# A change to a kernel

A Trainium2 kernel in raw Bass for eight cores. Each change is traced through the code before it is run; then its result is given, and at the end why.

## The inputs

From the reference program:

~~~python
kernel_name = 'mk_conv_attn_hybrid_d2_conv_nchw512_59d656'
~~~

The reference program's inputs, by name, type and shape, before any split over the cores:

~~~text
x: float32 [8, 512, 32, 32]
L0_conv_gn_w: float32 [512]
L0_conv_gn_b: float32 [512]
L0_conv_w_qkv: float32 [1536, 512]
L0_conv_b_qkv: float32 [1536]
L0_conv_w_proj: float32 [512, 512]
L0_conv_b_proj: float32 [512]
L1_attn_W_qkv: float32 [1536, 512]
L1_attn_b_qkv: float32 [1536]
L1_attn_W_out: float32 [512, 512]
L1_attn_b_out: float32 [512]
L1_ffn_qidx: int32 [512, 512]
L1_ffn_scales: float32 [4096]
L1_ffn_W: float32 [512, 512]
~~~

## The kernel

This version passes the check below. Parts that the changes do not touch are left out, as marked.

~~~python
from contextlib import ExitStack
import concourse.bass as bass
import numpy as np
from concourse import mybir
F32 = mybir.dt.float32
F32R = mybir.dt.float32r
I32 = mybir.dt.int32
ALU = mybir.AluOpType
ACT = mybir.ActivationFunctionType
AX_X = mybir.AxisListType.X
CORES = 8
P = 128
C, L = 512, 1024
CH = C // P
HEADS = 8
HD = C // HEADS
PAIRS = HEADS // 2
HALF = 512
SC = L // P
UNITS = PAIRS * SC
# ... lines 21 to 24 left out
HI, LO = 0, 1
ALL_PASSES = (0, 1, 2)
SPLITS = ((HI, HI), (LO, HI), (HI, LO))
Q_SCALE = HD ** -0.5
# ... lines 29 to 32 left out
QK_ORDER = [("K", 0, 0), ("Q", 0, 0), ("Q", 0, 1), ("K", 0, 1)]
QK_ORDER += [(kind, pair, half) for pair in range(1, PAIRS) for kind in ("Q", "K") for half in range(2)]
FIRST, SECOND, WHOLE = (0, 1), (2, 3), (0, 1, 2, 3)
DUOS = UNITS // 2
PROLOGUE = QK_ORDER[:4]
FILL = {
    0: ([("V", 0)], [("V", 1)]),
    1: ([("V", 2), ("Q", 1, 0)], [("V", 3)]),
    2: ([("V", 4), ("Q", 1, 1)], [("V", 5)]),
    3: ([("V", 6), ("K", 1, 0)], [("V", 7)]),
}
for _n, _tile in enumerate(QK_ORDER[7:]):
# ... lines 45 to 51 left out
for _duo in range(DUOS):
    _first, _second = FILL.get(_duo, ([], []))
    for _k in (2 * _duo - 1, 2 * _duo):
        _pair = max(_k, 0) // SC
        if _k == 2 * _duo - 1:
            _free = pv_banks(1 - _pair % 2)
            if _k % SC == SC - 1:
# ... lines 59 to 62 left out
        if _k >= 0 and _k % SC == 0:
# ... lines 64 to 69 left out
    earlier = [t for t, bank in BANK_USERS[:n] if bank == BANK[user]]
    return earlier[-1] if earlier else None
def tiles_of(kind, duo, place):
    return [t for t in FILL.get(duo, ([], []))[place] if (t[0] == "V") == (kind == "V") and t[0] != "W"]
# ... lines 74 to 76 left out
NF4_SLOPE = tuple(float(np.float32(NF4[first + 1] - NF4[first])) for first, _ in NF4_LINES)
# ... lines 78 to 84 left out
        at = 2 * (k - NF4_FIRST_UNIT)
        return range(at, at + 2)
    at = NF4_EARLY + k - NF4_THIN_UNIT
# ... lines 88 to 90 left out
        at = 2 * (k - NF4_FIRST_UNIT - 1) - 1
# ... lines 92 to 94 left out
    at = NF4_EARLY + k - NF4_THIN_UNIT - 1
# ... lines 96 to 98 left out
W_SUM = {k: (n // 3, n % 3 + 1) for n, k in enumerate((15, 17, 18, 22, 23, 25))}
# ... lines 100 to 102 left out
MAIN = ([("H", j) for j in range(8)] + [("K", n) for n in range(SC)] + [("V", n) for n in range(SC)]
        + [("WF", 0), ("WF", 1)] + [("M", p) for p in range(PAIRS)] + [("WF", 2), ("WF", 3)]
        + [("A", c) for c in range(CH)] + [("O", j) for j in range(8)] + [("Y", j) for j in range(8)])
MAIN_BANK = {t: n % 4 for n, t in enumerate(MAIN)}
WO_HEADS = (0, 2, 3, 1, 4, 6, 7, 5)
DEEP = 3
LAST_PARTS = (slice(0, HALF // 2), slice(HALF // 2, HALF))
# ... lines 110 to 112 left out
def program(nc, x, w_qk, w_v, w_proj, b_v0, vectors0, group_mean,
            w_kv, w_q, w_out, w_ffn, qidx, scales, b_k1, b_v1, vectors1, consts, out):
    with ExitStack() as ctx:
        def sem(name):
            return ctx.enter_context(nc.semaphore(name))
# ... lines 118 to 120 left out
        def place(name, at, shape, dt=F32):
# ... lines 122 to 126 left out
        wkv = place("wkv", 0, [P, 2, CH, 2 * C], F32R)
# ... lines 128 to 134 left out
        v1 = place("v1", 48, [P, 4, HEADS, HD + 1])
# ... lines 136 to 141 left out
        wp = place("wp", 80, [P, 2, CH, C], F32R)
# ... lines 143 to 147 left out
        qk_side = {"K": kk, "Q": qq}
        t_split = place("t_split", 96, [P, 2, CH, L], F32R)
        v_sb = place("v_sb", 128, [P, SC, C])
        raw_v = place("raw_v", 128, [P, CH, C])
        tok = place("tok", 128, [P, CH, L])
        probs = [place(f"probs{n}", at, [P, 2, L]) for n, at in enumerate((144, 152, 208))]
        ke = place("ke", 144, [P, SC, C])
# ... lines 155 to 159 left out
        a_sb = place("a_sb", 160, [P, 2, CH, L], F32R)
# ... lines 161 to 164 left out
        vs = place("vs", 216, [P, 2, 2, 2 * HD])
# ... lines 166 to 170 left out
        k_max_run = place("k_max_run", 199, [P, C])
# ... lines 172 to 178 left out
        cst = place("cst", 203.5, [P, 3, P])
        MEAN_OF, ONES, IDENT = range(3)
# ... lines 181 to 206 left out
        s_ps = [ctx.enter_context(nc.psum_tensor(f"scores{h}", [P, L], F32)) for h in range(2)]
        pv_ps = ctx.enter_context(nc.psum_tensor("pv_ps", [P, L], F32))
        fill_ps = [ctx.enter_context(nc.psum_tensor(f"fill{i}", [P, HALF], F32)) for i in range(2)]
        tile_ps = [fill_ps[0][:, :], fill_ps[1][:, :], pv_ps[:, 0:HALF], pv_ps[:, HALF:L]]
        main_ps = [fill_ps[0][:, :], fill_ps[1][:, :], s_ps[0][:, 0:HALF], s_ps[0][:, HALF:L]]
        rows_ps = s_ps[1][:, 0:HALF]
        last_ps = [main_ps[MAIN_BANK["Y", 7]][:, 0:HALF // 2], rows_ps[:, 0:HALF // 2]]
        var_ps = s_ps[1][:, HALF:HALF + 16].rearrange("p (j n) -> p j n", n=4)
        vec_ps = s_ps[1][:, HALF + 16:HALF + 32].rearrange("p (j n) -> p j n", n=4)
        ctx_ps = pv_ps[:, 0:PAIRS * (HD + 1)].rearrange("p (a n) -> p a n", n=HD + 1)
        kmax_ps = pv_ps[:, HALF:L]
        rstd_ps = [rows_ps, rows_ps, pv_ps[:, 0:HALF], pv_ps[:, HALF:L]]
        const_loaded, x_loaded, qk_loaded = sem("const_loaded"), [sem(f"x_loaded{i}") for i in range(CH)], [
            sem(f"qk_loaded{i}") for i in range(PAIRS)]
        wv_loaded, bv0_loaded, wp_loaded, const1_loaded = (sem(n) for n in (
            "wv_loaded", "bv0_loaded", "wp_loaded", "const1_loaded"))
        nf4_q_loaded, nf4_scale_loaded, wkv_loaded, rows1_loaded = (sem(n) for n in (
            "nf4_q_loaded", "nf4_scale_loaded", "wkv_loaded", "rows1_loaded"))
        res_loaded = [sem(f"res_loaded{i}") for i in range(CH)]
        wq_loaded, wffn_loaded, wo_loaded = sem("wq_loaded"), sem("wffn_loaded"), sem("wo_loaded")
        const_made, stats_done, gn_chain, gn_tile = sem("const_made"), sem("stats_done"), sem("gn_chain"), sem("gn_tile")
        gn_power, x_scaled, x_scaled_act, xn_hi = sem("gn_power"), sem("x_scaled"), sem("x_scaled_act"), sem("xn_hi")
        xn_lo, warm_set = sem("xn_lo"), sem("warm_set")
        qk_hi, qk_split, wv_hi, wv_split, wp_hi, wp_split = (sem(n) for n in (
            "wqk_hi", "wqk_split", "wv_hi", "wv_split", "wp_hi", "wp_split"))
        ready = {k: sem(f"{k}_tile_ready") for k in ("QK", "V", "W")}
        evacuated = {k: sem(f"{k}_tile_evacuated") for k in ("QK", "V", "W")}
        qk_tile_hi = sem("qk_tile_hi")
        scores_ready, max_ready, exp_done = ([sem(f"{n}{h}") for h in range(2)] for n in (
            "scores_ready", "max_ready", "exp_done"))
        max_joined, shift_ready, weight_ready, sums_weighed, sum_ready, factor_ready = (sem(n) for n in (
            "max_joined", "shift_ready", "weight_ready", "sums_weighed", "sum_ready", "factor_ready"))
        inv_ready, vs_ready, pv_done, a_raw, a_hi, a_done = (sem(n) for n in (
            "inv_ready", "vs_ready", "pv_done", "a_raw", "a_hi", "a_done"))
        a_last = sem("a_last")
        nf4_lined, nf4_folded, nf4_scaled, nf4_zero_set = (sem(n) for n in ("nf4_lined", "nf4_folded", "nf4_scaled", "nf4_zero_set"))
        w_summed, wkv_hi, wkv_split = (sem(n) for n in ("w_summed", "wkv_hi", "wkv_split"))
        made = {k: sem(f"l1_{k}_made") for k in ("H", "K", "V", "WF", "M", "A", "O", "Y")}
        left = {k: sem(f"l1_{k}_left_psum") for k in ("H", "K", "V", "WF", "M", "A", "O", "Y")}
        t_hi, t_lo, t2_ready, t2_hi, t2_lo = (sem(n) for n in ("t_hi", "t_lo", "t2_ready", "t2_hi", "t2_lo"))
        ob_parted, total_ready, mean_ready, centred, squared, sq_total_ready = (sem(n) for n in (
            "ob_parted", "total_ready", "mean_ready", "centred", "squared", "sq_total_ready"))
        var_ready, eps_added, rstd_ready, diag_ready, rows_ready, rows_copied = (sem(n) for n in (
            "var_ready", "eps_added", "rstd_ready", "diag_ready", "rows_ready", "rows_copied"))
        max_taken, max_turned, k_max_ready, k_diag_ready, k_max_rows, k_shifted, k_exp = (sem(n) for n in (
            "max_taken", "max_turned", "k_max_ready", "k_diag_ready", "k_max_rows", "k_shifted", "k_exp"))
        ones_set, ctx_cleared, ctx_made, k_inv_ready, ctx_done = (sem(n) for n in (
            "ones_set", "ctx_cleared", "ctx_made", "k_inv_ready", "ctx_done"))
        wq_summed, wq_centred, wl_summed, wl_centred, wl_hi, wl_split, wffn_hi, wffn_split, wo_hi, wo_split = (
            sem(n) for n in ("wq_summed", "wq_centred", "wl_summed", "wl_centred", "wl_hi", "wl_split",
# ... lines 257 to 262 stand in the diff
        scaled_ready, stored = sem("scaled_ready"), sem("stored")
        def cols(half):
            return slice(half * HALF, (half + 1) * HALF)
        def tile_count(t):
            if t[0] in "QK":
                return "QK", QK_ORDER.index(t) + 1
            return t[0], t[1] + 1
        def left_bank(user):
            if user[0] == "PV":
                return a_raw, 2 * user[1] + user[2] + 1
            kind, n = tile_count(user)
            return evacuated[kind], n * (CH if kind == "W" else 1)
        block = ctx.enter_context(nc.Block())
        @block.sync
        def _(sp):
            for i in range(2):
                sp.dma_start(x_in[:, i, :], x[i, :, :]).then_inc(x_loaded[i], 16)
            sp.dma_start(gmat[:, :], group_mean).then_inc(const_loaded, 16)
            sp.dma_start(bias0[:, :, :], vectors0).then_inc(const_loaded, 16)
            sp.dma_start(x_in[:, 2, :], x[2, :, :]).then_inc(x_loaded[2], 16)
            sp.dma_start(raw_qk[:, 0, :, :], w_qk[0, :, :, :]).then_inc(qk_loaded[0], 16)
            sp.dma_start(x_in[:, 3, :], x[3, :, :]).then_inc(x_loaded[3], 16)
            sp.dma_start(raw_v[:, :, :], w_v).then_inc(wv_loaded, 16)
# ... lines 286 to 288 left out
            sp.dma_start(cst[:, :, :], consts).then_inc(const1_loaded, 16)
# ... lines 290 to 304 left out
            sp.wait_ge(wkv_split, CH)
# ... lines 306 to 310 left out
            for j in range(8):
                o, half = j % CH, j // CH
                for n, part in enumerate(LAST_PARTS if j == 7 else [slice(0, HALF)]):
# ... lines 314 to 317 left out
        def _(pe):
            def split_product(out_ps, stationary, moving, steps=None, before_chunk=None):
                all_steps = [(c, a, m) for c in range(CH) for a, m in SPLITS]
                chunk = None
                for k in steps or range(len(all_steps)):
# ... lines 323 to 326 left out
                    mm = pe.matmul(out_ps, stationary(a, c), moving(m, c), start=(k == 0), stop=(k == len(all_steps) - 1))
                return mm
            def steps_of(chunks, passes=ALL_PASSES):
                return [len(SPLITS) * c + n for c in chunks for n in passes]
            def fill_tile(t, chunks, passes=ALL_PASSES):
                bank = tile_ps[BANK[t]]
                if 0 in chunks and 0 in passes and (before := bank_user_before(t)):
                    pe.wait_ge(*left_bank(before))
                steps = steps_of(chunks, passes)
# ... lines 336 to 340 left out
                if t[0] in "QK":
                    kind, pair, half = t
                    pe.wait_ge(qk_hi, 2 * pair + 2)
                    if 1 in passes:
                        pe.wait_ge(qk_split, 2 * pair + (1 if (kind == "Q") == (pair > 0) else 2))
                    n = 0 if kind == "Q" else P
                    mm = split_product(bank, lambda a, c: wqk[pair][:, a, c, n:n + P],
                                       lambda m, c: xn[:, m, c, cols(half)], steps, lambda c: input_ready(c, half))
                elif t[0] == "V":
                    s = t[1]
                    weights = wv_split if 2 in passes else wv_hi
                    mm = split_product(bank, lambda a, c: xn[:, a, c, s * P:(s + 1) * P], lambda m, c: wv[:, m, c, :], steps,
                                       lambda c: pe.wait_ge(weights, c + 1))
                else:
                    pe.wait_ge(w_summed, 3 * (t[1] + 1))
                    pe.wait_ge(const1_loaded, 32)
                    mm = pe.matmul(bank, cst[:, MEAN_OF, :], w_total[t[1]][:, :], start=True, stop=True)
                if CH - 1 in chunks and 2 in passes:
                    mm.then_inc(ready[tile_count(t)[0]], 1)
            def scores(k):
                pair, s = k // SC, k % SC
                if s % 4 == 0 and k > 0:
                    pe.wait_ge(evacuated["QK"], max(tile_count(("Q", pair, 1))[1], tile_count(("K", pair, s // 4))[1]))
                for half in range(2):
# ... lines 365 to 368 left out
                    for n, (a, m) in enumerate(SPLITS):
                        for h in range(2):
                            rows = slice(HD * h, HD * (h + 1))
                            mm = pe.matmul(s_ps[half][:, cols(h)], kk[rows, pair % 2, a, s * P:(s + 1) * P],
                                           qq[rows, pair % 2, m, cols(half)], start=(n == 0), stop=(n == len(SPLITS) - 1))
                    mm.then_inc(scores_ready[half], 1)
            def values(k):
                pair, s = k // SC, k % SC
                for half in range(2):
# ... lines 378 to 381 left out
                    for h in range(2):
                        mm = pe.matmul(tile_ps[bank][64 * h:64 * h + 64, :], vs[:, k % 2, half, h * HD:(h + 1) * HD],
                                       probs[k % DEEP][:, h, cols(half)], start=(s == 0), stop=(s == SC - 1))
                mm.then_inc(pv_done, 1)
            def main_bank(t):
                n = MAIN.index(t)
                if n >= 4:
                    kind, j = MAIN[n - 4]
                    pe.wait_ge(scaled_ready if kind == "Y" else left[kind], j + 1)
                return main_ps[MAIN_BANK[t]]
            def projection(j, chunks):
                o, half = j % CH, j // CH
                if 0 in chunks:
                    if j < 2:
                        last = [t for t, bank in BANK_USERS if bank == j][-1]
                        pe.wait_ge(*left_bank(last))
                    elif j < 4:
                        pe.wait_ge(exp_done[0], 2 * UNITS)
                    main_bank(("H", j))
                    pe.wait_ge(wp_split, CH)
                mm = split_product(main_ps[MAIN_BANK["H", j]], lambda a, c: wp[:, a, c, o * P:(o + 1) * P],
                                   lambda m, c: a_sb[:, m, c, cols(half)], [3 * c + n for c in chunks for n in range(3)],
                                   lambda c: pe.wait_ge(a_done, 2 * c + half + 1) if c < CH - 1 else pe.wait_ge(a_last, half + 1))
                if CH - 1 in chunks:
                    mm.then_inc(made["H"], 1)
# ... lines 407 to 451 left out
            for duo in range(DUOS):
                first, second = FILL.get(duo, ([], []))
                scores(2 * duo)
                for t in first:
                    if t == ("V", 0):
                        fill_tile(t, WHOLE, (0, 1))
                        fill_tile(t, WHOLE, (2,))
                    else:
                        fill_tile(t, WHOLE)
                for j, chunks in EARLY_H.get(duo, ()):
                    projection(j, chunks)
                scores(2 * duo + 1)
                for t in second:
                    fill_tile(t, WHOLE)
# ... lines 466 to 468 left out
            def mean(job):
                pe.wait_ge(total_ready, job + 1)
                if job == 0:
                    pe.wait_ge(exp_done[1], 2 * UNITS)
                elif job == 2:
                    pe.wait_ge(rows_copied, 2)
                else:
                    pe.wait_ge(centred, CH * job)
                pe.matmul(rows_ps, cst[:, MEAN_OF, :], totals[job % 2][:, :], start=True, stop=True).then_inc(mean_ready, 1)
            def variance(job):
                pe.wait_ge(sq_total_ready, job + 1)
                for n in range(4):
                    mm = pe.matmul(var_ps[:, job, n:n + 1], totals[job % 2][:, n * P:(n + 1) * P], cst[:, MEAN_OF, 0:1], start=True, stop=True)
                mm.then_inc(var_ready, 1)
            def rows_of_diagonal(out_ps):
                for part in (HI, LO):
                    mm = pe.matmul(out_ps, ones[:, :], diag[:, part, :, :].rearrange("p a n -> p (a n)"), start=(part == HI),
                                   stop=(part == LO))
                return mm
            def rstd_to_rows(job):
                pe.wait_ge(diag_ready, job + 1)
                if job == 0:
                    pe.wait_ge(centred, CH * 2)
                elif job == 1:
                    pe.wait_ge(rows_copied, job)
                if job == 0:
                    pe.wait_ge(ones_made, 1)
                rows_of_diagonal(rstd_ps[job]).then_inc(rows_ready, 1)
            def tokens_product(kind, n, chunks):
                bank = main_bank((kind, n)) if 0 in chunks else main_ps[MAIN_BANK[kind, n]]
                pe.wait_ge(t_lo, CH * (n // 4 + 1))
                if kind == "K" and n == 0:
                    pe.wait_ge(wkv_split, CH)
                at = 0 if kind == "K" else C
                mm = split_product(bank, lambda a, c: t_split[:, a, c, n * P:(n + 1) * P], lambda m, c: wkv[:, m, c, at:at + C],
                                   steps_of(chunks))
                if CH - 1 in chunks:
                    mm.then_inc(made[kind], 1)
            def context(n):
                pe.wait_ge(left["V"], n + 1)
                pe.wait_ge(k_exp, n + 1)
                for p in range(PAIRS):
                    for h in range(2):
                        d = (2 * p + h) * HD
                        mm = pe.matmul(ctx_ps[64 * h:64 * h + 64, p, :], ke[:, n, d:d + HD], v1[:, n % 4, 2 * p + h, :],
                                       start=(n == 0 and p == 0), stop=(n == SC - 1), skip_group_check=True)
                mm.then_inc(ctx_made, 1)
            def ffn_matrix(d):
                bank = main_bank(("WF", d))
# ... lines 518 to 520 left out
                split_product(bank, lambda a, m: wlora[:, a, m, d * P:(d + 1) * P], lambda b, m: wffn[:, b, m, :])\
                    .then_inc(made["WF"], 1)
            def context_matrices(g):
                upper, lower = slice(0, HD), slice(HD, P)
                first, second = 2 * g, 2 * g + 1
                banks = [main_bank(("M", p)) for p in (first, second)]
                pe.wait_ge(ctx_done, 1)
                pe.wait_ge(wq_centred, CH)
                for rows, p, to in ((upper, first, upper), (lower, first, lower), (upper, second, lower), (lower, second, upper)):
                    bank = banks[0 if rows is upper else 1]
                    mm = pe.matmul(bank[to], ctx_sb[rows, p, rows], wq[rows, p, :], start=True, stop=True)
                mm.then_inc(made["M"], 2)
            def query_bias():
                for p in range(PAIRS):
                    for h in range(2):
                        to = HD * (p % 2 if h == 0 else 1 - p % 2)
                        chunk = p // 2 * 2 + h
                        mm = pe.matmul(vec_ps[to:to + HD, 0, chunk:chunk + 1], ctx_sb[:, p, HD * h:HD * (h + 1)], bias1[:, BQ1, p:p + 1],
                                       start=True, stop=True)
                mm.then_inc(mb_made, 1)
            def output_bias():
                pe.wait_ge(ob_parted, PAIRS)
                for o in range(CH):
                    mm = pe.matmul(vec_ps[:, 1, o:o + 1], ob_parts[:, o * P:(o + 1) * P], cst[:, ONES, 0:1], start=True, stop=True)
                mm.then_inc(ob_made, 1)
            def attention_matrix(c):
                bank = main_bank(("A", c))
                if c == 0:
                    pe.wait_ge(wo_split, CH)
                split_product(bank, lambda a, p: m1[:, a, p, c * P:(c + 1) * P], lambda m, p: wo[:, m, p, :],
                              before_chunk=(lambda p: pe.wait_ge(left["M"], p + 1)) if c == 0 else None).then_inc(made["A"], 1)
            def attention_out(j, chunks):
                o, half = j % CH, j // CH
                bank = main_bank(("O", j)) if 0 in chunks else main_ps[MAIN_BANK["O", j]]
                mm = split_product(bank, lambda a, c: a_mat[:, a, c, o * P:(o + 1) * P], lambda m, c: t_split[:, m, c, cols(half)],
                                   steps_of(chunks), (lambda c: pe.wait_ge(left["A"], c + 1)) if j == 0 else None)
                if CH - 1 in chunks:
                    mm.then_inc(made["O"], 1)
            def ffn_out(j, chunks):
                o, half = j % CH, j // CH
                bank = main_bank(("Y", j)) if 0 in chunks else main_ps[MAIN_BANK["Y", j]]
                if j == 0:
                    pe.wait_ge(left["WF"], CH)
                if j < 7:
                    mm = split_product(bank, lambda a, c: wf[:, a, c, o * P:(o + 1) * P], lambda m, c: t2_split[:, m, c, cols(half)],
                                       steps_of(chunks), lambda c: pe.wait_ge(t2_lo, CH * half + c + 1))
                    if CH - 1 in chunks:
                        mm.then_inc(made["Y"], 1)
                else:
                    pe.wait_ge(centred, CH * 4)
# ... lines 571 to 613 stand in the diff
            query_bias()
            ffn_matrix(2)
            ffn_matrix(3)
            for c in range(CH):
                attention_matrix(c)
                if c == 1:
                    output_bias()
            for j in range(8):
                attention_out(j, FIRST)
                if j == 5:
                    mean(2)
                attention_out(j, SECOND)
            for j in range(7):
                ffn_out(j, early)
                if j == 4:
                    variance(3)
                ffn_out(j, [CH - 1])
                if j == 0:
                    variance(2)
                elif j == 1:
                    mean(3)
                elif j == 2:
                    rstd_to_rows(2)
                elif j == 5:
                    rstd_to_rows(3)
            ffn_out(7, WHOLE)
        @block.scalar
        def _(act):
# ... lines 642 to 646 left out
            def qk_tile(t):
                kind, pair, half = t
# ... lines 649 to 651 left out
                if pair > 1:
                    act.wait_ge(scores_ready[-1], SC * (pair - 1))
                add = bias0[:, BK, pair:pair + 1] if kind == "K" else bq_scaled[:, pair:pair + 1]
                nc.scalar.activation(qk_side[kind][:, pair % 2, HI, cols(half)], ps, ACT.Identity, bias=add).then_inc(qk_tile_hi, 1)
            def attention_hi(pair):
                act.wait_ge(pv_done, SC * (pair + 1))
# ... lines 658 to 663 left out
                else:
                    for half in range(2):
                        nc.scalar.activation(a_sb[:, HI, pair, cols(half)], pv_ps[:, cols(half)], ACT.Copy).then_inc(a_hi, 1)
            def attention_hi_of_raw(pair):
                if pair == 2:
                    act.wait_ge(nf4_lined, NF4_TOTAL)
                for half in range(2):
                    act.wait_ge(a_raw, 2 * pair + half + 1)
                    nc.scalar.activation(a_sb[:, HI, pair, cols(half)], a_whole[:, pair, cols(half)], ACT.Copy).then_inc(a_hi, 1)
# ... lines 673 to 713 left out
            for k in range(UNITS):
# ... lines 715 to 722 left out
                if k % SC == 1 and k > SC:
                    attention_hi(k // SC - 1)
                if k % SC == 2 and k > SC:
                    attention_hi_of_raw(k // SC - 1)
                if k in (0, 2, 4):
                    split_qk_weights(k // 2 + 1)
                elif k == 3:
                    act.wait_ge(wp_loaded, 16)
                    nc.scalar.activation(wp[:, HI, :, :], raw_p[:, :, :], ACT.Copy).then_inc(wp_hi, 1)
                for c in W_HI.get(k, ()):
                    act.wait_ge(ready["QK"], 16)
                    act.wait_ge(evacuated["W"], CH + c + 1)
                    nc.scalar.activation(wkv[:, HI, c, :], wkv_raw[:, c, :], ACT.Copy).then_inc(wkv_hi, 1)
            attention_hi(PAIRS - 1)
            def token_hi(j):
                o, half = j % CH, j // CH
                act.wait_ge(left["H"], j + 1)
                nc.scalar.activation(t_split[:, HI, o, cols(half)], tok[:, o, cols(half)], ACT.Copy).then_inc(t_hi, 1)
            def square(job, chunks=WHOLE):
# ... lines 742 to 748 left out
            def matrix_hi(kind, n, dst, signal):
                act.wait_ge(made[kind], n + 1)
                nc.scalar.activation(dst[:, HI, n, :], main_ps[MAIN_BANK[kind, n]], ACT.Copy).then_inc(signal, 1)
# ... lines 752 to 757 left out
            nc.scalar.activation(ones[:, :], cst[:, ONES, :], ACT.Copy).then_inc(ones_made, 1)
# ... lines 759 to 764 left out
            act.wait_ge(made["H"], 8)
# ... lines 766 to 775 left out
            for n in range(SC):
                act.wait_ge(k_shifted, n + 1)
                nc.scalar.activation(ke[:, n, :], ke[:, n, :], ACT.Exp).then_inc(k_exp, 1)
            act.wait_ge(made["V"], SC)
# ... lines 780 to 798 left out
            square(3, FIRST)
            copy_rows(2)
            square(3, SECOND)
            copy_rows(3)
        @block.vector
        def _(dve):
            def split_qk_weight(pair, n):
                dve.wait_ge(qk_hi, 2 * pair + n + 1)
                at = slice(n * P, (n + 1) * P)
# ... lines 808 to 813 left out
            def qk_tile(t):
                kind, pair, half = t
                dve.wait_ge(qk_tile_hi, QK_ORDER.index(t) + 1)
                ps = tile_ps[BANK[t]]
                side = qk_side[kind]
                add = bias0[:, BK, pair:pair + 1] if kind == "K" else bq_scaled[:, pair:pair + 1]
# ... lines 820 to 822 left out
            def v_tile(t):
                s = t[1]
                dve.wait_ge(ready["V"], s + 1)
# ... lines 826 to 828 left out
                nc.vector.tensor_tensor(v_sb[:, s, :], tile_ps[BANK[t]], bv0_rows[:, :], ALU.add)\
                    .then_inc(evacuated["V"], 1)
            def evacuate(tiles):
                for t in tiles:
                    if t[0] == "V":
                        v_tile(t)
                    elif t[0] in "QK":
# ... lines 836 to 848 left out
            def nf4_fold(step):
# ... lines 850 to 854 left out
                if j == PIECES - 1:
                    dve.wait_ge(nf4_folded, step)
                    if c == 0:
                        dve.wait_ge(ready["V"], SC)
# ... lines 859 to 861 left out
                first, part = NF4_LINES[j + 1]
                line = upper if j == 0 else nf4_line[:, NF4_SLOT[j + 1], :]
                dve.wait_ge(nf4_lined, PIECES * c + j + 2)
                if part == "B":
                    if j > 0:
                        dve.wait_ge(nf4_folded, step - 1)
                    before = nf4_zero[:, 0:1].to_broadcast([P, C]) if j == 0 else upper
                    ins = nc.vector.scalar_tensor_tensor(out=upper, in0=line, scalar=NF4[first], in1=before, op0=ALU.add, op1=ALU.max)
                else:
                    if j > 1:
                        dve.wait_ge(nf4_folded, step - 1)
                    ins = nc.vector.scalar_tensor_tensor(out=table, in0=line, scalar=NF4[first], in1=table, op0=ALU.add, op1=ALU.min)
# ... lines 874 to 892 left out
            def deviations(g):
                at = slice(2 * g, 2 * g + 2)
# ... lines 895 to 902 left out
            def variances(g):
                at = slice(2 * g, 2 * g + 2)
                dve.wait_ge(gn_tile, 2 * g + 2)
                nc.vector.tensor_scalar(g_var[:, at], s_ps[1][:, at], GN_EPS, None, ALU.add).then_inc(gn_chain, 1)
            def scale_and_shift(g):
                at = slice(2 * g, 2 * g + 2)
# ... lines 909 to 954 left out
            for k in range(UNITS):
# ... lines 956 to 965 left out
                evacuate(tiles_of("V", duo, place))
                for step in nf4_folds(k):
                    nf4_fold(step)
                for half, c in W_CENTRE.get(k, ()):
# ... lines 970 to 974 left out
            for c in range(CH):
                dve.wait_ge(wkv_hi, c + 1)
                nc.vector.tensor_tensor(wkv[:, LO, c, :], wkv_raw[:, c, :], wkv[:, HI, c, :].bitcast(F32), ALU.subtract)\
                    .then_inc(wkv_split, 1)
            for half in range(2):
                dve.wait_ge(a_hi, 2 * (PAIRS - 1) + half + 1)
                dve.wait_ge(ready["W"], 2)
                nc.vector.tensor_tensor(a_sb[:, LO, PAIRS - 1, cols(half)], pv_ps[:, cols(half)],
                                        a_sb[:, HI, PAIRS - 1, cols(half)].bitcast(F32), ALU.subtract).then_inc(a_last, 1)
            def token(j):
                o, half = j % CH, j // CH
                dve.wait_ge(made["H"], j + 1)
                dve.wait_ge(res_loaded[o], 16)
                nc.vector.scalar_tensor_tensor(out=tok[:, o, cols(half)], in0=main_ps[MAIN_BANK["H", j]],
                                               scalar=bias0[:, BP, o:o + 1], in1=x_res[:, o, cols(half)],
                                               op0=ALU.add, op1=ALU.add).then_inc(left["H"], 1)
            def token_lo(j):
                o, half = j % CH, j // CH
                dve.wait_ge(t_hi, j + 1)
                nc.vector.tensor_tensor(t_split[:, LO, o, cols(half)], tok[:, o, cols(half)],
                                        t_split[:, HI, o, cols(half)].bitcast(F32), ALU.subtract).then_inc(t_lo, 1)
# ... lines 996 to 1005 left out
            def identity_times(vec, n):
# ... lines 1007 to 1010 left out
                return nc.vector.tensor_tensor(diag[:, :, :, :].rearrange("p s a n -> p (s a) n"),
                                               cst[:, IDENT, :].unsqueeze(1).to_broadcast([P, 8, P]),
                                               vec_split[:, :, :].bitcast(F32).rearrange("p s a -> p (s a)").unsqueeze(2)
                                               .to_broadcast([P, 8, P]), ALU.mult)
            def rstd_diagonal(job):
                dve.wait_ge(rstd_ready, job + 1)
                if job == 2:
                    dve.wait_ge(k_max_rows, 1)
                elif job > 0:
                    dve.wait_ge(rows_ready, job)
                identity_times(rstd[:, job, :], job if job < 2 else job + 1).then_inc(diag_ready, 1)
            def keys(n):
                dve.wait_ge(made["K"], n + 1)
                dve.wait_ge(rstd_ready, n // 4 + 1)
                if n == 0:
                    dve.wait_ge(rows1_loaded, 32)
                nc.vector.scalar_tensor_tensor(out=ke[:, n, :], in0=main_ps[MAIN_BANK["K", n]], scalar=rstd[:, n // 4, n % 4:n % 4 + 1],
                                               in1=bk_rows[:, :], op0=ALU.mult, op1=ALU.add).then_inc(left["K"], 1)
                if n > 0:
                    dve.wait_ge(left["K"], n + 1)
                    if n > 1:
                        dve.wait_ge(max_taken, n - 1)
                    nc.vector.tensor_tensor(k_max_run[:, :], ke[:, 0, :] if n == 1 else k_max_run[:, :], ke[:, n, :], ALU.max)\
                        .then_inc(max_taken, 1)
            def vals(n):
                dve.wait_ge(made["V"], n + 1)
                if n == 0:
                    dve.wait_ge(ones_set, 1)
                elif n >= 4:
                    dve.wait_ge(ctx_made, n - 3)
                nc.vector.scalar_tensor_tensor(out=v1[:, n % 4, :, 0:HD],
                                               in0=main_ps[MAIN_BANK["V", n]].rearrange("p (h d) -> p h d", d=HD),
                                               scalar=rstd[:, n // 4, n % 4:n % 4 + 1],
                                               in1=bv1_rows[:, :].rearrange("p (h d) -> p h d", d=HD),
                                               op0=ALU.mult, op1=ALU.add).then_inc(left["V"], 1)
            def shift_keys(n):
                dve.wait_ge(k_max_rows, 1)
                nc.vector.tensor_tensor(ke[:, n, :], ke[:, n, :], kmax_ps, ALU.subtract).then_inc(k_shifted, 1)
            def matrix_lo(kind, n, dst, signal):
                dve.wait_ge(signal, n + 1)
                nc.vector.tensor_tensor(dst[:, LO, n, :], main_ps[MAIN_BANK[kind, n]], dst[:, HI, n, :].bitcast(F32),
                                        ALU.subtract).then_inc(left[kind], 1)
            token(0)
            token(1)
            token_lo(0)
            token(2)
            token_lo(1)
            token(3)
            token_lo(2)
            token_lo(3)
            token(4)
            centre(0)
            token(5)
            token_lo(4)
            token(6)
            token_lo(5)
            token(7)
            token_lo(6)
            token_lo(7)
            centre(1)
            add_eps(0)
            keys(0)
# ... lines 1073 to 1082 stand in the diff
            dve.wait_ge(wl_summed, CH)
            nc.vector.tensor_scalar(wl_mean[:, :], wl_sum[:, :], 1.0 / C, None, ALU.mult).then_inc(wl_averaged, 1)
            dve.wait_ge(wl_averaged, 1)
            for c in range(CH):
# ... lines 1087 to 1103 stand in the diff
            vals(5)
            dve.wait_ge(wq_summed, CH)
            nc.vector.tensor_scalar(wq_mean[:, :], wq_sum[:, :], 1.0 / C, None, ALU.mult).then_inc(wq_averaged, 1)
            vals(6)
            dve.wait_ge(wq_averaged, 1)
            for c in range(CH):
                nc.vector.tensor_scalar(wq[:, c, :], wq[:, c, :], wq_mean[:, c:c + 1], None, ALU.subtract).then_inc(wq_centred, 1)
            vals(7)
            dve.wait_ge(ctx_made, SC)
            nc.vector.reciprocal(k_inv[:, :], ctx_ps[:, :, HD]).then_inc(k_inv_ready, 1)
            dve.wait_ge(k_inv_ready, 1)
            dve.wait_ge(ctx_cleared, 1)
            for h in range(2):
                rows = slice(64 * h, 64 * h + 64)
                ins = nc.vector.tensor_tensor(ctx_sb[rows, :, rows], ctx_ps[rows, :, 0:HD],
                                              k_inv[rows, :].unsqueeze(2).to_broadcast([64, PAIRS, HD]), ALU.mult)
            ins.then_inc(ctx_done, 1)
            for d in range(2):
                matrix_lo("WF", d, wf, wf_hi)
            for p in range(PAIRS):
                matrix_lo("M", p, m1, m_hi)
            dve.wait_ge(mb_made, 1)
# ... lines 1126 to 1146 left out
            def token2(j):
                o, half = j % CH, j // CH
                dve.wait_ge(made["O"], j + 1)
# ... lines 1150 to 1152 left out
                nc.vector.tensor_tensor(scaled[:, j % 4, :], main_ps[MAIN_BANK["O", j]], rstd_rows[0][:, cols(half)], ALU.mult)\
# ... lines 1154 to 1163 left out
            def result(j):
# ... lines 1165 to 1170 left out
                parts = list(zip(last_ps, LAST_PARTS)) if j == 7 else [(main_ps[MAIN_BANK["Y", j]], slice(0, HALF))]
                for n, (ps, part) in enumerate(parts):
                    dve.wait_ge(made["Y"], j + n + 1)
# ... lines 1174 to 1176 left out
                    tokens = tok[:, o, cols(half)][:, part]
                    nc.vector.tensor_tensor(tokens, scaled[:, j % 4, part], tokens, ALU.add).then_inc(left["Y"], 1)
# ... lines 1179 to 1196 left out
            rstd_diagonal(2)
# ... lines 1198 to 1203 left out
            rstd_diagonal(3)
# ... lines 1205 to 1207 left out
        def _(pool):
# ... lines 1209 to 1220 left out
            def attention_lo(pair, half):
                pool.wait_ge(a_hi, 2 * pair + half + 1)
                nc.gpsimd.tensor_tensor(a_sb[:, LO, pair, cols(half)], a_whole[:, pair, cols(half)],
                                        a_sb[:, HI, pair, cols(half)].bitcast(F32), ALU.subtract).then_inc(a_done, 1)
            def nf4_line_of(step):
                c, j = step // PIECES, step % PIECES
                first, slope = NF4_LINES[j][0], NF4_SLOPE[j]
                if NF4_LINES[j] == (6, "A"):
                    first = 7
# ... lines 1230 to 1232 left out
                elif step == NF4_EARLY:
                    pool.wait_ge(ready["V"], SC)
                if j == 1 and c > 1:
                    pool.wait_ge(nf4_folded, PIECES * (c - 1))
                elif 2 <= j <= 4 and c > 0:
                    pool.wait_ge(nf4_folded, PIECES * (c - 1) + j + 3)
                elif j > 4:
# ... lines 1240 to 1242 left out
                nc.gpsimd.tensor_scalar(dst, nf4_q[:, c, :], -float(first), slope, ALU.add, ALU.mult).then_inc(nf4_lined, 1)
# ... lines 1244 to 1258 left out
            def scaled_values(k):
                pair, s, at = k // SC, k % SC, k % DEEP
# ... lines 1261 to 1264 left out
                if pair == 0:
                    pool.wait_ge(evacuated["V"], s + 1)
                if k >= 2:
                    pool.wait_ge(pv_done, k - 1)
                for half in range(2):
                    nc.gpsimd.tensor_tensor(vs[:, k % 2, half, :].rearrange("p (h d) -> p h d", h=2),
                                            v_sb[:, s, pair * P:(pair + 1) * P].rearrange("p (h d) -> p h d", h=2),
                                            factor[:, at, half, :].unsqueeze(2).to_broadcast([P, 2, HD]), ALU.mult).then_inc(vs_ready, 1)
            def w_sum(half, c):
                if c == 1:
                    pool.wait_ge(wkv_loaded, 16)
                    if half == 0:
                        pool.wait_ge(evacuated["V"], SC)
# ... lines 1278 to 1283 left out
            for k in range(UNITS):
# ... lines 1285 to 1302 left out
                if k in WP_LO:
                    c = WP_LO[k]
                    pool.wait_ge(wp_hi, 1)
                    nc.gpsimd.tensor_tensor(wp[:, LO, c, :], raw_p[:, c, :], wp[:, HI, c, :].bitcast(F32), ALU.subtract)\
                        .then_inc(wp_split, 1)
                if k > SC and k % SC in (3, 5):
                    attention_lo(k // SC - 1, k % SC // 2 - 1)
            joined_sums(UNITS - 1)
            scaled_values(UNITS - 1)
            def add_chunk(job, squares, c):
                half, buffer, before = job % 2, totals[job % 2], 4 * (job // 2) + (2 if squares else 0)
# ... lines 1314 to 1317 left out
                else:
                    pool.wait_ge(left["H"] if job < 2 else t2_ready, CH * half + c + 1)
                    if c == 1 and job == 0:
                        pool.wait_ge(ready["W"], 2)
                    elif c == 1 and job > 1:
                        pool.wait_ge(var_ready, job - 1)
                        pool.wait_ge(mb_made, 1)
                if c > 1:
                    pool.wait_ge(pool_sum[half], before + c - 1)
# ... lines 1327 to 1341 left out
            pool.wait_ge(left["H"], 8)
            nc.gpsimd.memset(v1[:, :, :, HD:HD + 1], 1.0).then_inc(ones_set, 1)
# ... lines 1344 to 1364 left out
def kernel(**inputs):
# ... lines 1366 to 1373 left out
    w0 = a["L0_conv_w_qkv"].reshape(HEADS, 3, HD, C)
    b0 = a["L0_conv_b_qkv"].reshape(HEADS, 3, HD)
# ... lines 1376 to 1380 left out
    shared = {
# ... lines 1382 to 1389 left out
        "w_out": chunked(a["L1_attn_W_out"].T.reshape(HEADS, HD, C)[list(WO_HEADS)].reshape(C, C)),
# ... lines 1391 to 1407 left out
~~~

## The check

Each version is built for the chip and then run in the instruction-level simulator with its race detector on. The run must end, and the outputs must be finite and agree with the reference within bounds. A version can fail by a data race, a semaphore race, a deadlock, NaN or inf, wrong values, a read of memory that it has not written, or a refusal by the build. The simulator fills memory that was never written with NaN and refuses most reads of bytes that still belong to an earlier tile.

## Change 1, to the kernel above

~~~diff
--- before.py
+++ after.py
@@ -257,6 +257,7 @@
                              "wffn_hi", "wffn_split", "wo_hi", "wo_split"))
         pool_sum = [sem(f"pool_sum{i}") for i in range(2)]
         vec_hi, vec_lo, ones_made = sem("vec_hi"), sem("vec_lo"), sem("ones_made")
+        rows_swap = sem("rows_swap")
         wl_averaged, wq_averaged = sem("wl_averaged"), sem("wq_averaged")
         wf_hi, m_hi, a_mat_hi = sem("wf_hi"), sem("m_hi"), sem("a_mat_hi")
         mb_made, mb_left, ob_made, ob_ready, biased = (sem(n) for n in ("mb_made", "mb_left", "ob_made", "ob_ready", "biased"))
@@ -571,43 +572,78 @@
                     for ps, part in zip(last_ps, LAST_PARTS):
                         split_product(ps, lambda a, c: wf[:, a, c, o * P:(o + 1) * P],
                                       lambda m, c: t2_split[:, m, c, cols(half)][:, part]).then_inc(made["Y"], 1)
+            def row_slot(quad, slot, banks, stationary, moving, signal, before=None):
+                pairs = ((0, 1), (2, 3), (1, 0), (3, 2))
+                if slot > 1:
+                    pe.wait_ge(rows_swap, 2 * quad + slot - 1)
+                steps = [(c, a, m) for c in range(CH) for a, m in SPLITS]
+                for at, (c, a, m) in enumerate(steps):
+                    if before and at % len(SPLITS) == 0:
+                        before(c)
+                    for h, i in enumerate(pairs[slot]):
+                        rows = slice(HD * h, HD * (h + 1))
+                        mm = pe.matmul(banks[i], stationary(i, a, c)[rows], moving(i, m, c)[rows],
+                                       start=(slot < 2 and at == 0), stop=(slot > 1 and at == len(steps) - 1))
+                if slot > 1:
+                    mm.then_inc(signal, 2)
+                else:
+                    mm.then_inc(rows_swap, 1)
+            def banks_of(kind, first, slot):
+                if slot < 2:
+                    for i in (2 * slot, 2 * slot + 1):
+                        main_bank((kind, first + i))
+                return [main_ps[MAIN_BANK[kind, first + i]] for i in range(4)]
+            def projections(slot):
+                banks = banks_of("H", 4, slot)
+                row_slot(0, slot, banks, lambda i, a, c: wp[:, a, c, i * P:(i + 1) * P], lambda i, m, c: a_sb[:, m, c, cols(1)], made["H"],
+                         lambda c: pe.wait_ge(a_done, 2 * c + 2) if c < CH - 1 else pe.wait_ge(a_last, 2))
+            def token_products(kind, group, slot):
+                banks = banks_of(kind, 4 * group, slot)
+                pe.wait_ge(t_lo, CH * (group + 1))
+                pe.wait_ge(wkv_split, CH)
+                at = 0 if kind == "K" else C
+                def tokens(i, a, c):
+                    n = 4 * group + i
+                    return t_split[:, a, c, n * P:(n + 1) * P]
+                row_slot({"K": 1, "V": 3}[kind] + group, slot, banks, tokens, lambda i, m, c: wkv[:, m, c, at:at + C], made[kind])
             early = range(CH - 1)
             projection(2, early)
             values(UNITS - 1)
             projection(3, early)
             for j in range(4):
                 projection(j, [CH - 1])
-            for j in range(4, 8):
-                projection(j, WHOLE)
-                if j == 5:
+            for slot in range(4):
+                projections(slot)
+                if slot == 1:
                     mean(0)
-            for n in range(SC):
-                tokens_product("K", n, FIRST)
-                if n == 2:
-                    variance(0)
-                elif n == 4:
-                    variance(1)
-                tokens_product("K", n, SECOND)
-                if n == 0:
-                    mean(1)
-                elif n == 4:
-                    rstd_to_rows(0)
-                elif n == 7:
-                    rstd_to_rows(1)
-            for n in range(SC):
-                tokens_product("V", n, FIRST)
-                if n == 1:
-                    pe.wait_ge(max_taken, SC - 1)
-                    for d in range(CH):
-                        mm = pe.transpose(kmax_ps[:, d * P:(d + 1) * P], k_max_run[:, d * P:(d + 1) * P], cst[:, IDENT, :])
-                    mm.then_inc(max_turned, 1)
-                elif n == 3:
-                    pe.wait_ge(k_diag_ready, 1)
-                    rows_of_diagonal(kmax_ps).then_inc(k_max_rows, 1)
-                tokens_product("V", n, SECOND)
-                for m in {5: [0, 1, 2], 7: [3, 4, 5, 6, 7]}.get(n, []):
-                    context(m)
+            for group in range(2):
+                for slot in range(4):
+                    token_products("K", group, slot)
+                    if (group, slot) == (0, 0):
+                        mean(1)
+                    elif (group, slot) == (0, 2):
+                        variance(0)
+                    elif (group, slot) == (1, 0):
+                        variance(1)
+                        rstd_to_rows(0)
+            rstd_to_rows(1)
+            for group in range(2):
+                for slot in range(4):
+                    token_products("V", group, slot)
+                    if (group, slot) == (0, 1):
+                        pe.wait_ge(max_taken, SC - 1)
+                        for d in range(CH):
+                            mm = pe.transpose(kmax_ps[:, d * P:(d + 1) * P], k_max_run[:, d * P:(d + 1) * P], cst[:, IDENT, :])
+                        mm.then_inc(max_turned, 1)
+                    elif (group, slot) == (1, 0):
+                        pe.wait_ge(k_diag_ready, 1)
+                        rows_of_diagonal(kmax_ps).then_inc(k_max_rows, 1)
+                    elif (group, slot) == (1, 2):
+                        for n in range(4):
+                            context(n)
             ffn_matrix(0)
+            for n in range(4, SC):
+                context(n)
             ffn_matrix(1)
             for g in range(PAIRS // 2):
                 context_matrices(g)
@@ -1073,10 +1109,10 @@
             keys(1)
             rstd_diagonal(0)
             keys(2)
+            keys(3)
             add_eps(1)
-            keys(3)
+            rstd_diagonal(1)
             keys(4)
-            rstd_diagonal(1)
             keys(5)
             keys(6)
             keys(7)
@@ -1087,17 +1123,15 @@
                 nc.vector.tensor_scalar(nf4_w[:, c, :], nf4_w[:, c, :], wl_mean[:, c:c + 1], None, ALU.subtract).then_inc(wl_centred, 1)
             dve.wait_ge(max_turned, 1)
             nc.vector.tensor_reduce(k_max[:, :], kmax_ps.rearrange("p (a n) -> p a n", n=P), AX_X, ALU.max).then_inc(k_max_ready, 1)
+            vals(0)
+            vals(1)
             dve.wait_ge(k_max_ready, 1)
             dve.wait_ge(rows_ready, 2)
             identity_times(k_max[:, :], 2).then_inc(k_diag_ready, 1)
-            vals(0)
-            vals(1)
             vals(2)
-            shift_keys(0)
-            shift_keys(1)
             vals(3)
-            shift_keys(2)
-            shift_keys(3)
+            for n in range(4):
+                shift_keys(n)
             for n in range(4, SC):
                 shift_keys(n)
             vals(4)
~~~

### Trace

1. Hunks in order.
 - New semaphore `rows_swap`.
 - PE: `row_slot`, `banks_of`, `projections`, `token_products` replace `projection(4..7)` and `tokens_product`. They use the four `main_ps` banks, `made` and `left`. The places of `mean`, `variance`, `rstd_to_rows`, the kmax transpose, `rows_of_diagonal(kmax_ps)` and `context` change, and `ffn_matrix(0)` now precedes `context(4..7)`.
 - DVE: `keys(3)` goes before `add_eps(1)`, and `rstd_diagonal(1)` before `keys(4)`.
 - DVE: `vals(0)`, `vals(1)` go before the k_max diagonal, and the `shift_keys` calls follow `vals(3)`.

2. Semaphore space. The printed declarations add up to about 145, so one more stays below the 256 on the core, of which some are reserved.

3. Arithmetic of `row_slot`, traced for H (quad 0).
 - Slot 0: rows 0-63 go to i=0, rows 64-127 to i=1. Slot 1: i=2 and i=3.
 - Slot 2: rows 0-63 to i=1, rows 64-127 to i=0. Slot 3: i=3 and i=2.
 - Each bank gets both halves of K, 12 steps each.
 - `wp[:, a, c, i * P:...]` with `cols(1)` matches j=4+i, where o=i and half=1. For K group 1, i=3 gives n=7, tokens 896 to 1023, as before.
 The sums are the same products.

4. Accumulation flags. `start=(slot < 2 and at == 0)` fires once per bank, in two different banks within one slot. Slots 2 and 3 never start, so they add where the bits are set. Does another `start` clear a bank between slots 0 and 2? `mean` writes `rows_ps` (s_ps[1]), `variance` the other half of s_ps[1], and the transposes pv_ps[512:]. None is a `main_ps` bank. The partial sums survive.

5. Can two row tiles write one bank at once? The Trainium skill's PSUM page says that two TensorE writes from different row tiles into one bank and quadrant collide, and that software must order them. Slot 0 ends with `mm.then_inc(rows_swap, 1)`, and slot 2 starts with `pe.wait_ge(rows_swap, 2 * quad + slot - 1)`.
 - Quad 0: slot 2 waits 1, slot 3 waits 2. Quad 1: 3 and 4. Quad 4 (V group 1): 9 and 10.
 - Increments before slot 2 of quad q: 2q+2, of which slot 0's is number 2q+1. Slot 3 needs 2q+2, which is slot 1's.
 The increment sits on the slot's last matmul. The TensorE page says matmuls complete in program order, so both tiles of the slot have ended. This closes the swap.

6. Next quad against the last. Slot 0 and slot 1 call `main_bank` on their own two banks. H4/H5 wait left H 1, 2; H6/H7 wait 3, 4. K0..K3 wait left H 5..8, K4..K7 wait left K 1..4, V0..V3 left K 5..8, V4..V7 left V 1..4. A read bank is also a finished bank, so no tile of the previous quad is still writing.

7. Readiness. `mm.then_inc(signal, 2)` at slot 2 takes made H from 4 to 6, when i=0 and i=1 are whole; slot 3 takes it to 8. `token(4)` waits 5 and `token(6)` waits 7. K and V count 2, 4, 6, 8. Each reader's threshold is crossed only after its bank's last matmul.

8. Input waits. `a_done` 2c+2 is the half-1 threshold, and `a_last` 2 likewise. `wp_split` was waited for by `projection(2, early)` on PE. `t_lo` and `wkv_split` are waited for in every slot.

9. Deadlock around H and K.
 - `mean(0)` after slot 1 needs total_ready 1, hence left H 4, from tokens 0-3 of products already made.
 - K(0,0) needs left H 6. DVE passes `centre(0)` before `token(5)`, and `mean(0)` is issued.
 - `mean(1)` needs left H 8 and centred 4, both reachable.
 - K(1,0) needs left K 2. `keys(0)` needs rstd_ready 1, from `variance(0)`, issued after (0,2).
 - `variance(1)` and `rstd_to_rows(0)` follow (1,0) and need diag_ready 1, from `rstd_diagonal(0)` after `keys(1)`.
 - K(1,1) needs left K 4: `keys(3)` now precedes `add_eps(1)`, so DVE reaches it without further PE help. With the old order it would still have come after variance(1).
 - `rstd_diagonal(1)` needs rows_ready 1, issued after (1,0). `keys(4)` then waits made K 5, given by (1,2), which waits for nothing from DVE.
 - `rstd_to_rows(1)` needs diag_ready 2 and rows_copied 1. The ACT order around copying is left out.
 No cycle in the printed lines.

10. var_ps bank: can `variance(1)` meet `add_eps(0)` on DVE? K(1,0) waited left K 2, and `keys(0)` follows `add_eps(0)` through rstd_ready. Ordered. `rstd_to_rows(0)` into `rows_ps` waits centred 8, after both centres have read it.

11. V phase.
 - The transposes after (0,1) wait max_taken 7, which `keys(7)` gives.
 - DVE reduces, then `vals(0)`, `vals(1)` need made V 2, from (0,2). PE reaches that without DVE. V(1,0) needs left V 2: supplied.
 - k_diag_ready then needs k_max_ready and rows_ready 2, both issued.
 - V(1,1) needs left V 4: `vals(2)`, `vals(3)` stand ahead of the shifts and need made V 4, from (0,3).
 - `shift_keys` needs k_max_rows, issued after (1,0).
 - `context(0..3)` after (1,2) need left V 4 and k_exp 4: supplied.

12. v1 ring. `vals(4)` overwrites slot 0 after ctx_made 1, and `vals(7)` after ctx_made 4; both come from `context(0..3)`. `vals(6)` passes wq_summed, whose producer is left out, but the order relative to made V is unchanged. `vals(0)` moving earlier keeps `ones_set`, and that memset already writes v1.

13. `ffn_matrix(0)` before `context(4..7)`. Its bank waits left V 5, from `vals(4)`, which needs made V 5 and ctx_made 1. Contexts 4..7 need left V 8 and k_exp 8, and none of these waits on a later PE item. DVE's `ctx_made` 8 wait precedes `matrix_lo("WF")`, but `ffn_matrix(1)` needs only left V 6. No cycle.

14. Side effect of that move: ACT's `matrix_hi("WF", 0)` writes `wf` once made WF is 1, and that no longer implies contexts 4..7 have read `ke` and `v1`. Whether `wf` shares their bytes is decided by placements that are left out. Nothing printed shows an overlap.

15. Operand legality. The 64-row fp32r operands at partitions 0 and 64 are the form `scores` uses. `[rows]` on an access pattern has the form of `bank[to]`. Outputs are 512 fp32, one bank.

16. Forecast: the riskiest new access is the second row tile's accumulation into a bank that the other tile just wrote, closed by the `rows_swap` wait. The remaining doubt is the hidden placement of `wf` and the hidden ACT and Pool orders. A pass is expected.

Verdict before the run: it passes the check (chance of passing: 75 in 100).

### Result

The version passed the check.

## Why change 1 passed

A near version failed with a data race:

~~~text
PsumBankConflict: PSUM bank conflict (core 0): PE WRITE(fill1) and the earlier PE WRITE(fill1) both use PSUM bank 7, partitions 0-31, and nothing orders them: the earlier instruction is PE instruction #892 and engine PE is only synchronized with PE instructions through #868. PSUM collision: two Tensor Engine matmuls from different row tiles (stationary operands at SBUF partitions 64 and 0, tiling mode 64x128) write the same PSUM bank quadrant (partitions 0-127 and 0-127) without ordering. The PE array runs different row tiles of one tiling mode concurrently; on trn2 this is NRT error 1004 (PSUM_COLLISION) at 4 or more fp32 columns per matmul and silently wrong sums at 1-2 columns.
[cut]
~~~

From that version to this one:

~~~diff
--- before.py
+++ after.py
@@ -258,4 +258,5 @@
         pool_sum = [sem(f"pool_sum{i}") for i in range(2)]
         vec_hi, vec_lo, ones_made = sem("vec_hi"), sem("vec_lo"), sem("ones_made")
+        rows_swap = sem("rows_swap")
         wl_averaged, wq_averaged = sem("wl_averaged"), sem("wq_averaged")
         wf_hi, m_hi, a_mat_hi = sem("wf_hi"), sem("m_hi"), sem("a_mat_hi")
@@ -572,6 +573,8 @@
                         split_product(ps, lambda a, c: wf[:, a, c, o * P:(o + 1) * P],
                                       lambda m, c: t2_split[:, m, c, cols(half)][:, part]).then_inc(made["Y"], 1)
-            def row_slot(slot, banks, stationary, moving, signal, before=None):
+            def row_slot(quad, slot, banks, stationary, moving, signal, before=None):
                 pairs = ((0, 1), (2, 3), (1, 0), (3, 2))
+                if slot > 1:
+                    pe.wait_ge(rows_swap, 2 * quad + slot - 1)
                 steps = [(c, a, m) for c in range(CH) for a, m in SPLITS]
                 for at, (c, a, m) in enumerate(steps):
@@ -584,4 +587,6 @@
                 if slot > 1:
                     mm.then_inc(signal, 2)
+                else:
+                    mm.then_inc(rows_swap, 1)
             def banks_of(kind, first, slot):
                 if slot < 2:
@@ -591,5 +596,5 @@
             def projections(slot):
                 banks = banks_of("H", 4, slot)
-                row_slot(slot, banks, lambda i, a, c: wp[:, a, c, i * P:(i + 1) * P], lambda i, m, c: a_sb[:, m, c, cols(1)], made["H"],
+                row_slot(0, slot, banks, lambda i, a, c: wp[:, a, c, i * P:(i + 1) * P], lambda i, m, c: a_sb[:, m, c, cols(1)], made["H"],
                          lambda c: pe.wait_ge(a_done, 2 * c + 2) if c < CH - 1 else pe.wait_ge(a_last, 2))
             def token_products(kind, group, slot):
@@ -601,5 +606,5 @@
                     n = 4 * group + i
                     return t_split[:, a, c, n * P:(n + 1) * P]
-                row_slot(slot, banks, tokens, lambda i, m, c: wkv[:, m, c, at:at + C], made[kind])
+                row_slot({"K": 1, "V": 3}[kind] + group, slot, banks, tokens, lambda i, m, c: wkv[:, m, c, at:at + C], made[kind])
             early = range(CH - 1)
             projection(2, early)
~~~

`row_slot` splits each product into two 64-row halves. For one output bank the halves come from different row tiles: slot 0 writes bank i=1 from rows 64-127, slot 2 from rows 0-63. The deciding rule is in the message and on the Trainium skill's PSUM page: different row tiles of one tiling mode must not write one bank quadrant unordered, and queue order alone does not prevent that.

Slots 0 and 1 end with `mm.then_inc(rows_swap, 1)`. Slots 2 and 3 begin with `pe.wait_ge(rows_swap, 2 * quad + slot - 1)`. For quad 0 the values are 1 and 2, and for quad 4 they are 9 and 10. Each is reached exactly by the increment of the slot that last wrote the same two banks. Between quads, `main_bank` waits for the reader of each bank.

The near version lacks exactly the `rows_swap` semaphore with that wait and that increment, and the `quad` argument. Its message names two PE writes to `fill1`, stationary operands at partitions 64 and 0, tiling mode 64x128. `fill1` is `main_ps[1]`, so the pair is likely slot 0 and slot 2 of one quad; the message does not name the quad. The kernel before the change did these products over all 128 rows, so they used no second row tile. The simulator pass itself says nothing of a chip.

The trace in hindsight. The forecast was right, and step 5 decided it, with counts that recompute.

Step 9, "which waits for nothing from DVE", is false: slot (1,2) runs `pe.wait_ge(t_lo, CH * (group + 1))`, value 8, and `wkv_split`, both DVE increments. Both were already met when the first matmul of (1,0) ran. The same step says that `variance(1)` needs diag_ready 1, which is also false: it waits for `sq_total_ready` 2, and only `rstd_to_rows(0)` waits for `diag_ready`.

Step 11, "PE reaches that without DVE", holds only from the transposes on. Before them, PE waits for left K 7 and 8 and for `max_taken` 7. `keys(6)` and `keys(7)` supply these before the DVE waits for `max_turned`.

None of this changes the finding.

Steps 9, 12 and 14 rested on left-out ACT lines, Pool lines or placements. The pass settles these doubts for the simulator, including whether the early write of `wf` conflicts with the reads of `ke` or `v1`.

To carry over. When a matmul's contraction is split over row tiles of one tiling mode that accumulate into one PSUM bank, check that a semaphore wait that covers the last matmul of the first tile's group, or an explicit drain, stands before the other tile's first write to that bank, and recount a wait's value for every group.
